# A change to a kernel

A Trainium2 kernel in raw Bass. Each change is traced through the code before it is run; then its result is given, and at the end why.

## The inputs

From the reference program:

~~~python
kernel_name = 'mk_gnn_preln_d1_gnn_r64_127d04'
~~~

The reference program's inputs, by name, type and shape:

~~~text
x: float32 [100000, 128]
src: int32 [25000]
dst: int32 [25000]
edge_weight: float32 [25000]
L0_gnn_W1: float32 [128, 256]
L0_gnn_b1: float32 [256]
L0_gnn_Wrel2: float32 [256, 256]
L0_gnn_brel2: float32 [256]
L0_gnn_Wroot2: float32 [256, 256]
L0_gnn_Wrel3: float32 [256, 128]
L0_gnn_brel3: float32 [128]
L0_gnn_Wroot3: float32 [256, 128]
L0_gnn_g0: float32 [128]
L0_gnn_be0: float32 [128]
L0_gnn_g1: float32 [256]
L0_gnn_be1: float32 [256]
L0_gnn_g2: float32 [256]
L0_gnn_be2: float32 [256]
L0_gnn_g3: float32 [128]
L0_gnn_be3: float32 [128]
~~~

## The kernel

This version passes the check below. Parts that the changes do not touch are left out, as marked.

~~~python
from contextlib import ExitStack
import concourse.bass as bass
from concourse import mybir
FP = mybir.dt.float32
FR = mybir.dt.float32r
BF = mybir.dt.bfloat16
I32 = mybir.dt.int32
U8 = mybir.dt.uint8
ALU = mybir.AluOpType
ACT = mybir.ActivationFunctionType
AXIS = mybir.AxisListType
P = 128
C = 128
TC = C + 2
G = 8
W = P * G
EG = 4
CW = P * EG
CH = W // CW
NS = 4
LS = 8
ES = 2
PS = 125
FIRST_TILES, FIRST_EDGES, AT_TILE = 88, 40, 92
RSQRT_SEED = 0x5f3759df
EPS = 1e-5
NODES, EDGES = 100000, 25000
PAIR = 2 * W
TILES, CHUNKS = -(-NODES // W), -(-EDGES // CW)
MASK = -3.0e38
# ... lines 31 to 34 left out
class Phase:
# ... lines 36 to 39 left out
    def sb(self, name, shape, dt=FP):
        return self.memory.enter_context(self.nc.sbuf_tensor(f"{self.name}_{name}", shape, dt))
    def pb(self, name, banks):
        return self.memory.enter_context(self.nc.psum_tensor(f"{self.name}_{name}", [128, banks, 512], FP))
    def sem(self, name):
        s = self.memory.enter_context(self.nc.semaphore(f"{self.name}_{name}"))
        self.sems.append(s)
        return s
    def slots(self, name, n):
        return [self.sem(f"{name}{j}") for j in range(n)]
    def start(self):
        self.ctx = self.nc.Block()
        return self.ctx.__enter__()
    def __exit__(self, kind, *rest):
        if kind is None:
            self.ctx.__exit__(None, None, None)
            if self.sems:
                with self.nc.Block() as block:
                    @block.gpsimd
                    def _(pool):
                        for first, past in runs(sorted(s.num for s in self.sems)):
                            pool.sem_clear(range(first, past))
# ... lines 62 to 65 left out
def wait_use(eng, sem, i, per=1, upto=None, base=0):
    if isinstance(i, int) and i < 0:
        return
    eng.wait_ge(sem, i * per + (base + (per if upto is None else upto)))
# ... lines 70 to 101 left out
def side_by_side(ph, rounds, works, total=None, last={}, tail=1):
    block = ph.start()
# ... lines 104 to 113 left out
    def _(sp):
        run(sp, "sync")
    @block.gpsimd
    def _(pool):
        run(pool, "gpsimd")
    @block.scalar
    def _(act):
        run(act, "scalar")
    @block.tensor
    def _(pe):
        run(pe, "tensor")
    @block.vector
    def _(dve):
        run(dve, "vector")
def before(i, j, d, slots):
    return i - (d - j + slots - 1) // slots if d > j else i, (j - d) % slots
def order_of(slots, total, moves):
    order = list(range(total))
    for _ in range(moves):
        last = order[:slots]
        order = order[slots:] + [last[p % slots] for p in range(total - slots, total)]
    return order
def build(nc, x, src, dst, ew, prm, out):
    N, E = x.shape[0], src.shape[0]
    NT, EC = TILES, CHUNKS
    NP, EP = NT * W, EC * CW
    DI = -(-NT // NS)
    LI = -(-NT // LS)
    ET, TS = EP // P, E // PS
    TB = -(-ET // 128)
    TR = ET // TB
# ... lines 145 to 151 left out
    BN = NT * CH + EC
    def dram(name, shape, dt=FP):
        return nc.dram_tensor(name, shape, dt, kind="Internal").ap()
    h0 = dram("h0_rows", (N + EP, TC))
# ... lines 156 to 160 left out
    tab = [None] + [dram(f"agg_rows{n}", (EP + P, k * C)) for n, k in ((1, 1), (2, 2))]
    r_same = dram("row_same", (EP,), U8)
    r_ew = dram("row_weight", (EP,))
    r_isrc = dram("row_inv_deg_src", (EP,))
    r_rs = dram("row_rsqrt_deg_dst", (E,))
    r_neg_edge = dram("row_neg_edge", (EP,), BF)
    r_out = dram("row_out_node", (E,), I32)
# ... lines 168 to 174 left out
    with keep:
        def sb(name, shape, dt=FP):
            return keep.enter_context(nc.sbuf_tensor(name, shape, dt))
        ident = sb("ident", [128, 128])
# ... lines 179 to 192 left out
        out_c = sb("out_cols", [P, ET], I32)
        ew_c = sb("weight_cols", [P, ET])
        tiles_first = sb("tiles_first", [1, 2, EC], I32)
        zeros_c = sb("zeros_c", [128, 1])
        no_edge_row = sb("no_edge_row", [P, 1, 1])
        neg_share = sb("neg_share_of_dst", [128, 1])
# ... lines 199 to 207 left out
        dst_c, inv_c = middle_sb("dst_cols", [P, ET], I32), middle_sb("inv_deg_src_cols", [P, ET])
        front = middle.enter_context(ExitStack())
        def front_sb(name, shape, dt=FP):
            return front.enter_context(nc.sbuf_tensor(name, shape, dt))
        wroot[2], wfold[1] = front_sb("wroot2", [C, 2, H1]), front_sb("w1_fold", [C, 1, H1])
        moments = front_sb("moments0", [C, TC])
        tiles_norm = front_sb("tiles_norm", [1, 4, EC], I32)
        mval = front_sb("map_values", [P, ET, 2])
        src_c = front_sb("src_cols", [P, ET], I32)
        gathered = {key: [keep.enter_context(nc.semaphore(f"sw_{key}{j}")) for j in range(n)]
# ... lines 218 to 235 stand in the diff
            pad_b, pad_m = ph.sb("pad_zero", [1, EP - E], U8), ph.sb("pad_mask", [1, EP - E], BF)
# ... lines 237 to 253 stand in the diff
                sp.dma_start(w_b[:, :], flat(ew)).then_inc(edge_in, 16)
                sp.wait_ge(fill, 2)
                sp.dma_start(dp_b[0:1, 1:TS], dst[0:TS - 1].rearrange("(a t) -> a t", a=1)).then_inc(edge_in, 16)
# ... lines 257 to 311 stand in the diff
                pool.memset(zeros_c[:, :], 0.0).then_inc(cst, 1)
# ... lines 313 to 401 stand in the diff
            xt, ho = ph.sb("ln_x", [P, LS, G, C]), ph.sb("ln_ho", [P, LS, G, TC])
            bs = ph.sb("ln_bs", [P, LS, G, 6])
            rs, nb, df, d2 = (ph.sb(f"ln_{n}", [P, LS, G]) for n in ("rstd", "nbias", "dif", "dif2"))
# ... lines 405 to 414 stand in the diff
                    sp.dma_start(tile_of(h0, k), ho[0:held(k), j, :, :]).then_inc(stored[j], 16)
# ... lines 416 to 423 stand in the diff
                    wait_use(dve, got[j], i, 16)
                    for g in range(G):
                        ins = dve.bn_stats(bs[:, j, g, :], xt[:, j, g, :])
                        if g == G - 1:
                            ins.then_inc(mom[j], 1)
                        if between:
                            between(2 * g)
                            between(2 * g + 1)
                def pair_steps(a):
                    part = slice(a, a + 2)
                    at = lambda t: t[:, part, :]
                    bits = lambda t: t[:, part, :].bitcast(I32)
                    both = lambda n: bs[:, part, :, n::3]
                    y, t = at(rs), at(nt)
                    todo = [
                        lambda: [dve.tensor_reduce(at(sm), both(1), AXIS.X, ALU.add),
                                 dve.tensor_reduce(at(q), both(2), AXIS.X, ALU.add)],
                        lambda: [dve.tensor_scalar(at(nm), at(sm), -0.5, None, ALU.mult),
                                 dve.tensor_scalar(at(q), at(q), 1.0 / C, EPS, ALU.mult, ALU.add),
# ... lines 443 to 456 left out
                def scales(i, j):
                    todo = pair_steps(j) if j % 2 == 0 else []
                    last = len(todo) - 1
                    def step_(n):
                        if n > last:
# ... lines 462 to 464 left out
                            wait_use(dve, mom[j + 1], i)
                            wait_use(dve, hn[j], i - 1)
                            wait_use(dve, hn[j + 1], i - 1)
                        else:
                            wait_use(dve, step[j], i, last, n)
                        todo[n]()[-1].then_inc(step[j] if n < last else nrm[j], 1)
                    i2, j2 = (i + 1 if j + 2 >= LS else i), (j + 2) % LS
                    if isinstance(i2, int) and i2 * LS + j2 >= NT:
                        for n in range(len(todo)):
# ... lines 474 to 485 stand in the diff
                    wait_use(act, stored[j], i - 1, 16)
                    wait_use(act, summed[j], i - 1)
                    for g in range(G):
                        ins = act.activation(ho[:, j, g, 0:C], xt[:, j, g, :], ACT.Relu, bias=nb[:, j, g:g + 1], scale=rs[:, j, g:g + 1])
# ... lines 490 to 498 stand in the diff
                        ins = pe.matmul(ps[:, 0, 0:TC], ho[0:rows, j, g, 0:C], ho[0:rows, j, g, :],
                                        start=first and g == 0, stop=final and g == G - 1, skip_group_check=True)
                    ins.then_inc(summed[j], 1)
                return LS, [(3, gram)], None
            return dict(sync=sync, vector=vector, scalar=scalar, tensor=tensor)
        def gated(pool, table, g, per, parts):
            counts = [pool.value_load(table[0:1, row, g:g + 1], min_val=1, max_val=most) for row, (most, _) in enumerate(parts)]
# ... lines 506 to 514 stand in the diff
                            gated(pool, tiles_norm, t // EG, 16, ((LI, stored[0:2]), (LI - 1, stored[2:4]), (LI - 1, stored[4:6]), (LI - 1, stored[6:8])))
                            pool.sem_inc(gate, 1)
                        rows = P if t < ET - 1 else LAST
                        pool.indirect_dma_start(h0[:, :], bass.IndirectOffsetOnAxis(ap=out_c[0:rows, t:t + 1], axis=0),
                                                mval[0:rows, t, :], None, element_offset=C).then_inc(sem, 16)
                    pool.wait_ge(sem, 16 * ET)
                return LS, [], end
            return dict(gpsimd=gpsimd)
        def dense_group(i, j, c):
            tile = i * NS + j
            return tile * CH + c + (EC if isinstance(i, int) and tile >= FIRST_TILES else 0)
        def first_groups(dve, ph, st, per, blocks, st_d):
            G0 = FIRST_TILES * CH + FIRST_EDGES
            s, mv = ph.sem("first_steps"), ph.sb("first_mv", [C, blocks, 2])
            def aggregate():
# ... lines 530 to 538 left out
                dve.tensor_scalar(one[:, :, :, 0], wide(0), 0.0, float(G0 * CW // 2), ALU.mult, ALU.add).then_inc(s, 1)
                dve.tensor_copy(one[:, :, :, 1], wide(0)).then_inc(s, 1)
                dve.tensor_scalar(one[:, :, :, 2], wide(1), float(G0 * CW // 2), None, ALU.mult).then_inc(s, 1)
                dve.wait_ge(s, blocks + 3)
            return aggregate
        def dense_rows(ph, ps, st_d):
            got, flag, msk, tu, ev, mm, rl, st, sto = (ph.slots(f"dn_{n}", NS) for n in (
                "in", "flag", "masked", "turned", "column", "product", "relu", "stat", "stored"))
            gate = ph.sem("dn_gate")
# ... lines 548 to 552 left out
            def sync(sp):
                def load(i, j):
                    k = i * NS + j
                    wait_use(sp, tu[j], i - 1, CH)
                    sp.dma_start(ht[:, j, :, :], tile_of(h0, order[k] if isinstance(i, int) else k + 3 * NS, NP)).then_inc(got[j], 16)
# ... lines 558 to 563 left out
                def end():
                    for j in range(NS):
                        sp.wait_ge(sto[j], 16 * uses(NS, j, NT - NS))
                        sp.wait_ge(kept[j], 16)
                return NS, [(0, load), (6, store)], end
            def tensor(pe):
# ... lines 570 to 582 left out
                def turn(c):
                    def columns(i, j):
# ... lines 585 to 593 left out
            def scalar(act):
                def column(c):
                    def evict(i, j):
                        wait_use(act, tu[j], i, CH, c + 1)
                        i2, j2 = before(i, j, 2, NS)
                        wait_use(act, mm[j2], i2, per)
                        act.activation(hc[:, j % 2, c * CW:(c + 1) * CW], ps[:, c, 0:CW], ACT.Copy).then_inc(ev[j], 1)
                    return evict
                def relu(m):
                    def evict(i, j):
# ... lines 604 to 606 left out
                        for c in range(CH):
                            u = m * CH + c
                            wait_use(act, mm[j], i, per, u + 1)
                            act.activation(ho[:, j, m, c * CW:(c + 1) * CW], ps[:, 2 + u % 2, 0:CW],
                                           ACT.Relu, bias=bfold[1][:, m:m + 1]).then_inc(rl[j], 1)
                    return evict
                return NS, [(4, column(0)), (5, relu(0)), (4, column(1)), (5, relu(1))], None
            def vector(dve):
                def mask(i, j):
                    wait_use(dve, got[j], i, 16)
                    dve.tensor_scalar(fl[:, j, :, :], ht[:, j, :, C:C + 1], float(EP), None, ALU.is_ge).then_inc(flag[j], 1)
# ... lines 618 to 628 left out
                def end():
                    for j in range(NS):
                        dve.wait_ge(st[j], per * uses(NS, j))
                return NS, [(2, mask), (6, statistics)], end
            return dict(sync=sync, tensor=tensor, scalar=scalar, vector=vector)
        def edge_rows(ph, ps, st_d):
# ... lines 635 to 637 left out
            gate, gate_c, gate_d, gate_l, z0 = (ph.sem(f"ed_{x}") for x in ("gate", "gate_coefficients", "gate_stat", "gate_load", "zero_set"))
# ... lines 639 to 641 left out
            xs, ms, se, xd = (ph.sb(f"ed_{n}", [C, ES, CW]) for n in ("src", "message", "sum", "dst"))
# ... lines 643 to 655 left out
            def gpsimd(pool):
                def end():
# ... lines 658 to 669 left out
            def sync(sp):
                def load(i, j):
# ... lines 672 to 675 left out
                    sp.dma_start(ss[:, j, :], line(r_same, k)).then_inc(in_s[j], 16)
                    sp.dma_start(mk[0:1, j, :], by_chunk(r_neg_edge)[k]).then_inc(in_m[j], 16)
# ... lines 678 to 689 left out
                def end():
                    for j in range(ES):
                        for s in (sto_h, sto_t, sto_d):
                            sp.wait_ge(s[j], 16 * uses(ES, j))
                return HALVES, [(3, chunk(load, 0)), (5, chunk(store_src, 0)), (8, chunk(store_table, 0)), (8, chunk(store_dst, 1))], end
            def tensor(pe):
# ... lines 696 to 712 left out
                def dst(i, j):
# ... lines 714 to 737 left out
            def scalar(act):
                def columns(i, j, part):
# ... lines 740 to 758 left out
            def vector(dve):
# ... lines 760 to 798 left out
                def end():
                    for j in range(ES):
                        dve.wait_ge(st_d[j], 2 * uses(ES, j))
                        dve.wait_ge(used[j], uses(ES, j))
# ... lines 803 to 806 left out
        def dense_layer(ph, n, kb, mb, h_in, h_out, ps, st_d, ho=None):
# ... lines 808 to 839 left out
                def end():
                    for j in range(NS):
                        sp.wait_ge(sto[j], 16 * uses(NS, j, NT - NS))
                        sp.wait_ge(kept[j], 16)
# ... lines 844 to 903 left out
                def end():
                    for j in range(NS):
                        dve.wait_ge(st[j], per * uses(NS, j))
# ... lines 907 to 915 left out
        def edge_layer(ph, n, ps, slots, st_d):
# ... lines 917 to 986 left out
                def end():
                    for j in range(slots):
                        if n == 2 or j == 1:
                            sp.wait_ge(sto_d[j], 16 * uses(slots, j))
                        if n == 2:
                            for s in (sto_t, sto_s):
                                sp.wait_ge(s[j], 16 * uses(slots, j))
# ... lines 994 to 996 left out
            def gpsimd(pool):
                def end():
                    for k in range(EC):
                        i, j = divmod(k, slots)
                        wait_use(pool, tu[j], i - 1, ks)
                        pool.sem_inc(gate, 1)
                        for g in range(EG):
                            t = k * EG + g
                            pool.indirect_dma_start(tg[:, j, g, :], None, tab[n - 1][:, :],
                                                    bass.IndirectOffsetOnAxis(ap=pos_c[:, t:t + 1], axis=0)).then_inc(gat[j], 16)
                return slots, [], end
# ... lines 1008 to 1100 left out
            def vector(dve):
# ... lines 1102 to 1152 left out
                def end():
                    for j in range(slots):
                        dve.wait_ge(st_d[j], mb * uses(slots, j))
# ... lines 1156 to 1238 left out
        def fold(ph, n, blocks, groups, weight, folded, b_in, b_out, ps=None):
# ... lines 1240 to 1243 left out
            s, pd = ph.sem("fold_steps"), ph.sem("fold_bias")
# ... lines 1245 to 1247 left out
            if n == 1:
                turned, inv_rows, inv_out = ph.sem("fold_turned"), ph.sb("fold_inv_rows", [TR, TB, P]), ph.sem("fold_inv_out")
                evicted = ph.sem("fold_evicted")
            def scalar(act):
                if n == 1:
                    act.wait_ge(turned, TB)
                    for b in range(TB):
                        act.activation(inv_rows[:, b, :], ps[0:TR, 4, b * P:(b + 1) * P], ACT.Copy).then_inc(evicted, 1)
                    act.wait_ge(evicted, TB)
                    act.dma_start(r_isrc.rearrange("(b t p) -> t b p", b=TB, p=P), inv_rows[:, :, :]).then_inc(inv_out, 16)
                    act.wait_ge(inv_out, 16)
            def vector(dve):
                done = [0]
                def link(ins):
                    done[0] += 1
                    ins.then_inc(s, 1)
                    dve.wait_ge(s, done[0])
                if n == 0:
# ... lines 1266 to 1268 left out
                    dve.tensor_scalar(t1[:, :], moments[:, C + 1:TC], 1.0 / N, None, ALU.mult).then_inc(s, 1)
                    done[0] += 1
                else:
# ... lines 1272 to 1274 left out
                    dve.wait_ge(s, done[0])
# ... lines 1276 to 1284 left out
                dve.wait_ge(s, done[0])
                link(dve.tensor_tensor(t3[:, :], t1[:, :], t1[:, :], ALU.mult))
                link(dve.tensor_tensor(t2[:, :], t2[:, :], t3[:, :], ALU.subtract))
                dve.wait_ge(s, done[0])
# ... lines 1289 to 1320 left out
            def tensor(pe):
                if n == 1:
                    pe.wait_ge(s, 1)
                    for b in range(TB):
                        pe.transpose(ps[0:TR, 4, b * P:(b + 1) * P], inv_c[:, b * TR:(b + 1) * TR], ident[:, :]).then_inc(turned, 1)
# ... lines 1326 to 1340 left out
        def output(ph, name, slots, groups, bank0, ps):
# ... lines 1342 to 1347 left out
            sto, gate = dense_stored, ph.sem(f"{name}_gate")
# ... lines 1349 to 1353 left out
            def sync(sp):
# ... lines 1355 to 1367 left out
                def end():
                    for j in range(slots):
                        sp.wait_ge(sto[j], 16 * uses(slots, j))
                return slots, [(head, load)] + ([(head + slots - 1, store)] if dense else []), end if dense else None
            def gpsimd(pool):
                def end():
                    for k in range(EC):
                        pool.wait_ge(sm[k % slots], k // slots + 1)
                        gated(pool, tiles_first, k, 16, ((DI, dense_stored[0:2]), (DI - 1, dense_stored[2:4])))
                        pool.sem_inc(gate, 1)
                        for t in range(k * EG, (k + 1) * EG):
                            rows = P if t < ET - 1 else LAST
                            pool.indirect_dma_start(out[:, :], bass.IndirectOffsetOnAxis(ap=out_c[0:rows, t:t + 1], axis=0),
                                                    (rows_even, rows_odd)[k % ES][0:rows, k // ES, t % EG, :], None, compute_op=ALU.add).then_inc(gathered["out"][0], 16)
                    pool.wait_ge(gathered["out"][0], 16 * ET)
                return slots, [], None if dense else end
            def scalar(act):
                def affine(i, j):
                    from_sb = not dense and j == 0
                    if from_sb:
                        wait_use(act, tr[j], i - 1, banks)
                    elif not held_over(i):
                        wait_use(act, got[j], i - dense, 16)
                    act.activation(hi[:, j, :], rows_even[:, i, :, :].rearrange("c g w -> c (g w)") if from_sb else hi[:, j, :], ACT.Identity,
                                   bias=(sft[3] if dense else above_quiet)[:, 0:1], scale=sca[3][:, 0:1]).then_inc(aff[j], 1)
                return slots, [(head, affine)], None
# ... lines 1394 to 1404 left out
            def vector(dve):
                def add(i, j):
# ... lines 1407 to 1409 left out
                    for b in range(banks):
                        wait_use(dve, tr[j], i, banks, b + 1)
                        part = slice(b * gb, (b + 1) * gb)
                        rows = ot[:, j, part, :] if dense else (rows_even, rows_odd)[j][:, i, :, :]
                        turned = ps[0:P, bank0 + (j % 2) * banks + b, 0:gb * C].rearrange("p (g c) -> p g c", g=gb)
                        if dense:
                            ins = dve.tensor_tensor(rows, turned, xt[:, j, part, :], ALU.add)
                        else:
                            ins = dve.tensor_copy(rows, turned)
                        ins.then_inc(sm[j], 1)
                return slots, [(head, add)], None
# ... lines 1421 to 1427 stand in the diff
            st_d = ph.slots("ed_dst_stat", ES)
            edges, edges_turn = edge_rows(ph, ps, st_d)
            side_by_side(ph, DI, [edges, dense_rows(ph, ps, st_d), edges_turn],
                         last=fold(ph, 1, 2, BN, wroot[2], wfold[2], bias[2], bfold[2], ps), tail=NS)
        front.close()
        with Phase(nc, "l2") as ph:
            ps = ph.pb("ps", 8)
            st_d = ph.slots("ed_dst_stat", ES)
            edges, edges_top, edges_rest = edge_layer(ph, 2, ps, ES, st_d)
            side_by_side(ph, DI, [edges, edges_top, dense_layer(ph, 2, 2, 2, h1, h2, ps, st_d), edges_rest],
                         last=fold(ph, 2, 2, BN, wroot[3], wfold[3], bias[3], bfold[3], ps))
# ... lines 1439 to 1441 left out
        rows_even = sb("rows_dst_even", [P, -(-EC // ES), EG, C])
        with Phase(nc, "l3") as ph:
            ps = ph.pb("ps", 8)
            st_d = ph.slots("ed_dst_stat", ES)
            side_by_side(ph, DI, [edge_layer(ph, 3, ps, ES, st_d), dense_layer(ph, 3, 2, 1, h2, h3, ps, st_d, ho_keep)],
                         last=fold(ph, 3, 1, BN, None, None, None, None))
# ... lines 1448 to 1468 left out
~~~

## The check

Each version is built for the chip and then run in the instruction-level simulator with its race detector on. The run must end, and the outputs must be finite and agree with the reference within bounds. A version can fail by a data race, a semaphore race, a deadlock, NaN or inf, wrong values, a read of memory that it has not written, or a refusal by the build. The simulator fills memory that was never written with NaN and refuses most reads of bytes that still belong to an earlier tile. The race detector takes semaphore waits and drains, with what follows from them, as order. Queue order serves between TensorE's matmuls and transposes, except in the row-tile case below; on another engine it does not order a compute instruction's write after an earlier compute instruction's read, whatever the distance. It also counts as data races, when nothing orders them, two engines on one PSUM bank and 32-partition quadrant, reads included; two matmuls from different row tiles of one tiling mode into one bank and quadrant; and two Pool instructions in which different Q7 cores both read or both write the same 16 partitions, the cores being counted from each operand's start partition. A wait on an engine's compute instruction covers its earlier compute instructions. Most reads of SBUF or PSUM bytes last written under another tensor's name are refused, padding included.

## Change 1, to the kernel above

~~~diff
--- before.py
+++ after.py
@@ -218,18 +218,20 @@
                     for key, n in (("map", 1), ("rows", ES), ("out", 1))}
         stood = [0] * ES
         STEPS, CONSTANTS = 28, 12
-        with Phase(nc, "setup") as ph:
+        def prepare_edges(ph):
             wl, cst = ph.sem("weights_in"), ph.sem("constants")
             edge_in, fill = ph.sem("edges_in"), ph.sem("filled")
             ds, ps_, ob = ph.sem("dve_steps"), ph.sem("pe_steps"), ph.sem("rows_out")
-            last_in, compared = ph.sem("last_nodes_in"), ph.sem("compared")
+            last_in, compared, warmed = ph.sem("last_nodes_in"), ph.sem("compared"), ph.sem("warmed")
+            blanked, rows_in, rows_ready, turned = (ph.sem(n) for n in ("blanked", "rows_in", "rows_ready", "turned"))
+            counted, rows_back, columns = ph.sem("counted"), ph.sem("rows_back"), ph.sem("columns")
             d_b, dp_b, dn_b = (ph.sb(n, [PS, TS], I32) for n in ("dst_b", "dst_prev", "dst_next"))
             w_b = ph.sb("ew_b", [PS, TS])
             pos_i, pos_t = ph.sb("pos_i", [PS, TS], I32), ph.sb("pos_t", [P, ET], I32)
             same, zeros, pa, sc, last = (ph.sb(n, [PS, TS]) for n in ("same", "zeros", "prefix_all", "segsum", "last"))
             arow, brow, crow = ph.sb("arow", [1, PS]), ph.sb("brow", [1, PS]), ph.sb("crow", [1, PS + 1])
-            carry, last_sum = ph.sb("carry", [PS, 1]), ph.sb("last_sum", [PS, 1])
-            pos_n, dif, deg, root, halves = (ph.sb(n, [PS, TS]) for n in ("pos_n", "dif", "degree", "rsqrt_degree", "halves"))
+            carry, last_sum, warm = ph.sb("carry", [PS, 1]), ph.sb("last_sum", [PS, 1]), ph.sb("warm", [128, 1])
+            pos_n, dif, deg, root, halves = (ph.sb(n, [PS, TS]) for n in ("pos_n", "edge_dif", "degree", "rsqrt_degree", "edge_halves"))
             neg, same_row = ph.sb("neg_edge", [PS, TS], BF), ph.sb("same_row", [PS, TS], U8)
             sidx = ph.sb("out_node", [PS, TS], I32)
             own_zero_row = ph.sb("own_zero_row", [P, 1], I32)
@@ -237,17 +239,16 @@
             last_node, last_pair = ph.sb("last_node", [1, EC], I32), ph.sb("last_pair", [1, EC], I32)
             shares_first, shares_norm = ph.sb("shares_first", [1, 2, EC], I32), ph.sb("shares_norm", [1, 4, EC], I32)
             ones, zero_row = ph.sb("ones", [P, 128]), ph.sb("zero_row", [P, 2 * TC])
-            pst, pst2, pst3, pst4 = ph.pb("ps", 1), ph.pb("ps2", 1), ph.pb("ps3", 1), ph.pb("ps4", 5)
+            small, pst4 = ph.pb("edge_ps", 1), ph.pb("edge_rows_ps", 3)
+            pst, pst2, pst3 = small[:, 0, 0:128], small[:, 0, 128:256], small[:, 0, 256:257]
+            column = lambda n: pst4[0:P, n // 2, n % 2 * 256:n % 2 * 256 + ET]
             rows_i, rows_f = ph.sb("rows_i", [TR, 3, TB, P], I32), ph.sb("rows_f", [TR, 5, TB, P])
-            blanked, rows_in, rows_ready, turned = (ph.sem(n) for n in ("blanked", "rows_in", "rows_ready", "turned"))
-            counted, rows_back = ph.sem("counted"), ph.sem("rows_back")
-            block = ph.start()
+            WEIGHTS = 16
             def rows_of(eng, to, row, done):
                 eng.dma_start(to[:, 0, :], row[0:TR * P].rearrange("(t p) -> t p", p=P)).then_inc(done, 16)
                 eng.dma_start(to[0:TR - 1, 1, :], row[TR * P:(ET - 1) * P].rearrange("(t p) -> t p", p=P)).then_inc(done, 16)
                 eng.dma_start(to[TR - 1:TR, 1, 0:LAST], row[(ET - 1) * P:E].rearrange("(t p) -> t p", t=1)).then_inc(done, 16)
-            @block.sync
-            def _(sp):
+            def sync(sp):
                 flat = lambda r: r[0:E].rearrange("(p t) -> p t", t=TS)
                 pad = lambda r: r[E:EP].rearrange("(o t) -> o t", o=1)
                 sp.dma_start(d_b[:, :], flat(dst)).then_inc(edge_in, 16)
@@ -257,55 +258,64 @@
                 sp.dma_start(dp_b[1:PS, :], dst[TS - 1:E - 1].rearrange("(p t) -> p t", t=TS)).then_inc(edge_in, 16)
                 sp.dma_start(dn_b[0:PS - 1, :], dst[1:E - TS + 1].rearrange("(p t) -> p t", t=TS)).then_inc(edge_in, 16)
                 sp.dma_start(dn_b[PS - 1:PS, 0:TS - 1], dst[E - TS + 1:E].rearrange("(a t) -> a t", a=1)).then_inc(edge_in, 16)
-                sp.wait_ge(blanked, 2)
-                rows_of(sp, rows_i[:, 0, :, :], src, rows_in)
-                rows_of(sp, rows_i[:, 1, :, :], dst, rows_in)
-                rows_of(sp, rows_f[:, 2, :, :], ew, rows_in)
-                sp.dma_start(last_node[:, 0:EC - 1], dst[0:(EC - 1) * CW].rearrange("(o g e) -> o g e", o=1, g=EC - 1)[:, :, CW - 1],
-                             allow_slow_non_contiguous=True).then_inc(last_in, 16)
-                sp.dma_start(last_node[:, EC - 1:EC], dst[E - 1:E].rearrange("(o t) -> o t", o=1)).then_inc(last_in, 16)
-                sp.wait_ge(ds, STEPS)
-                sp.dma_start(flat(r_rs), root[:, :]).then_inc(ob, 16)
-                sp.dma_start(flat(r_out), sidx[:, :]).then_inc(ob, 16)
-                sp.wait_ge(ob, 32)
-                rows_of(sp, rows_i[:, 2, :, :], r_out, rows_back)
-                rows_of(sp, rows_f[:, 4, :, :], r_rs, rows_back)
-                sp.dma_start(flat(r_same), same_row[:, :]).then_inc(ob, 16)
-                sp.dma_start(flat(r_neg_edge), neg[:, :]).then_inc(ob, 16)
-                sp.dma_start(flat(r_ew), w_b[:, :]).then_inc(ob, 16)
-                sp.wait_ge(cst, CONSTANTS)
-                sp.dma_start(pad(r_same), pad_b[:, :]).then_inc(ob, 16)
-                sp.dma_start(pad(r_neg_edge), pad_m[:, :]).then_inc(ob, 16)
-                sp.dma_start(pad(r_ew), zero_row[0:1, 0:EP - E]).then_inc(ob, 16)
-                for n in (1, 2):
-                    sp.dma_start(tab[n][EP:EP + P, :], zero_row[:, 0:n * C]).then_inc(ob, 16)
-                sp.dma_start(h0[N:N + 2 * P, :].rearrange("(p a) c -> p (a c)", a=2), zero_row[:, :]).then_inc(ob, 16)
-                sp.dma_start(h0[N + 2 * P:NP, :], zero_row[0:NP - N - 2 * P, 0:TC]).then_inc(ob, 16)
-                sp.wait_ge(rows_back, 16 * 6)
-                sp.wait_ge(ob, 16 * 12)
-            @block.scalar
-            def _(act):
+                def behind_load(tile):
+                    if tile == 5:
+                        sp.wait_ge(blanked, 2)
+                        rows_of(sp, rows_i[:, 0, :, :], src, rows_in)
+                        rows_of(sp, rows_i[:, 1, :, :], dst, rows_in)
+                        rows_of(sp, rows_f[:, 2, :, :], ew, rows_in)
+                        sp.dma_start(last_node[:, 0:EC - 1], dst[0:(EC - 1) * CW].rearrange("(o g e) -> o g e", o=1, g=EC - 1)[:, :, CW - 1],
+                                     allow_slow_non_contiguous=True).then_inc(last_in, 16)
+                        sp.dma_start(last_node[:, EC - 1:EC], dst[E - 1:E].rearrange("(o t) -> o t", o=1)).then_inc(last_in, 16)
+                    if tile == 6:
+                        sp.wait_ge(cst, CONSTANTS)
+                        sp.dma_start(pad(r_same), pad_b[:, :]).then_inc(ob, 16)
+                        sp.dma_start(pad(r_neg_edge), pad_m[:, :]).then_inc(ob, 16)
+                        sp.dma_start(pad(r_ew), zero_row[0:1, 0:EP - E]).then_inc(ob, 16)
+                        sp.wait_ge(edge_in, 16 * 6)
+                        sp.dma_start(flat(r_ew), w_b[:, :]).then_inc(ob, 16)
+                    if tile == 7:
+                        for n in (1, 2):
+                            sp.dma_start(tab[n][EP:EP + P, :], zero_row[:, 0:n * C]).then_inc(ob, 16)
+                        sp.dma_start(h0[N:N + 2 * P, :].rearrange("(p a) c -> p (a c)", a=2), zero_row[:, :]).then_inc(ob, 16)
+                        sp.dma_start(h0[N + 2 * P:NP, :], zero_row[0:NP - N - 2 * P, 0:TC]).then_inc(ob, 16)
+                    if tile == 10:
+                        sp.wait_ge(ds, STEPS)
+                        sp.dma_start(flat(r_rs), root[:, :]).then_inc(ob, 16)
+                        sp.dma_start(flat(r_out), sidx[:, :]).then_inc(ob, 16)
+                    if tile == 11:
+                        sp.wait_ge(ob, 16 * 10)
+                        rows_of(sp, rows_i[:, 2, :, :], r_out, rows_back)
+                        rows_of(sp, rows_f[:, 4, :, :], r_rs, rows_back)
+                        sp.dma_start(flat(r_same), same_row[:, :]).then_inc(ob, 16)
+                        sp.dma_start(flat(r_neg_edge), neg[:, :]).then_inc(ob, 16)
+                def end():
+                    sp.wait_ge(rows_back, 16 * 6)
+                    sp.wait_ge(ob, 16 * 12)
+                return behind_load, end
+            def scalar(act):
                 act.dma_start(w1[:, 0, :], prm["W1"]).then_inc(wl, 16)
                 for t, name in ((wroot[2], "Wroot2"), (wroot[3], "Wroot3"), (wrel[2], "Wrel2"), (wrel[3], "Wrel3")):
                     act.dma_start(t[:, :, :], prm[name].rearrange("(k p) n -> p k n", p=C)).then_inc(wl, 16)
                 vectors = [(bias[1], "b1"), (bias[2], "brel2"), (bias[3], "brel3")]
                 vectors += [(gam[n], f"g{n}") for n in range(4)] + [(bet[n], f"be{n}") for n in range(4)]
+                assert 5 + len(vectors) == WEIGHTS
                 for t, name in vectors:
                     act.dma_start(t[:, :], prm[name].rearrange("(k p) -> p k", p=C), allow_slow_non_contiguous=True).then_inc(wl, 16)
-                act.wait_ge(wl, 16 * (5 + len(vectors)))
-            @block.gpsimd
-            def _(pool):
+                act.wait_ge(cst, CONSTANTS)
+                act.activation(warm[:, :], zeros_c[:, :], ACT.Relu).then_inc(warmed, 1)
+            def gpsimd(pool):
                 pool.memset(dp_b[:, :], -1).then_inc(fill, 1)
                 pool.memset(dn_b[:, :], -1).then_inc(fill, 1)
+                pool.iota(own_zero_row[:, :], pattern=[[0, 1]], base=EP, channel_multiplier=1).then_inc(cst, 1)
                 pool.memset(rows_i[:, :, :, :], 0).then_inc(blanked, 1)
                 pool.memset(rows_f[:, :, :, :], 0.0).then_inc(blanked, 1)
                 pool.memset(ident[:, :], 0.0).then_inc(cst, 1)
                 pool.iota(pos_i[:, :], pattern=[[1, TS]], base=0, channel_multiplier=TS).then_inc(cst, 1)
-                pool.wait_ge(cst, 1)
+                pool.wait_ge(cst, 2)
                 pool.affine_select(out=ident[:, :], in_=ident[:, :], compare_op=ALU.not_equal, fill=1.0,
                                    base=0, pattern=[[-1, 128]], channel_multiplier=1).then_inc(cst, 1)
                 pool.iota(pos_t[:, :].rearrange("p (k g) -> p k g", g=EG), pattern=[[CW, EC], [1, EG]], base=0, channel_multiplier=EG).then_inc(cst, 1)
-                pool.iota(own_zero_row[:, :], pattern=[[0, 1]], base=EP, channel_multiplier=1).then_inc(cst, 1)
                 pool.memset(ones_row[:, :], 1.0).then_inc(cst, 1)
                 pool.memset(mask_rows[:, :, :], 0.0).then_inc(cst, 1)
                 pool.memset(ones[:, :], 1.0).then_inc(cst, 1)
@@ -313,89 +323,118 @@
                 pool.memset(zero_row[:, :], 0.0).then_inc(cst, 1)
                 pool.memset(pad_b[:, :], 0).then_inc(cst, 1)
                 pool.memset(pad_m[:, :], MASK).then_inc(cst, 1)
-            @block.tensor
-            def _(pe):
+                pool.wait_ge(columns, 6)
+            def tensor(pe):
                 pe.wait_ge(cst, CONSTANTS)
-                pe.wait_ge(ds, 4)
-                pe.matmul(pst[0:1, 0, 0:PS], pa[:, TS - 1:TS], ident[0:PS, 0:PS], start=True, stop=True).then_inc(ps_, 1)
-                pe.matmul(pst2[0:1, 0, 0:PS], sc[:, TS - 1:TS], ident[0:PS, 0:PS], start=True, stop=True).then_inc(ps_, 1)
-                pe.wait_ge(ds, 7)
-                pe.matmul(pst3[0:PS, 0, 0:1], crow[0:1, 0:PS], ident[0:1, 0:1], start=True, stop=True).then_inc(ps_, 1)
-                pe.wait_ge(counted, 1)
-                pe.matmul(pst[0:128, 0, 0:1], ones[0:PS, :], last_sum[:, :], start=True, stop=True).then_inc(ps_, 1)
-                for n, ready in ((0, 1), (1, 1), (2, 1), (3, 2), (4, 2)):
+                pe.wait_ge(ds, 5)
+                pe.matmul(pst[0:1, 0:PS], pa[:, TS - 1:TS], ident[0:PS, 0:PS], start=True, stop=True).then_inc(ps_, 1)
+                pe.matmul(pst2[0:1, 0:PS], sc[:, TS - 1:TS], ident[0:PS, 0:PS], start=True, stop=True).then_inc(ps_, 1)
+                pe.wait_ge(ds, 8)
+                pe.matmul(pst3[0:PS, 0:1], crow[0:1, 0:PS], ident[0:1, 0:1], start=True, stop=True).then_inc(ps_, 1)
+                def turn_rows(n, ready):
                     pe.wait_ge(rows_ready, ready)
                     for b in range(TB):
-                        ins = pe.transpose(pst4[0:P, n, b * TR:(b + 1) * TR], rows_f[:, n, b, :], ident[0:TR, 0:TR])
+                        ins = pe.transpose(column(n)[:, b * TR:(b + 1) * TR], rows_f[:, n, b, :], ident[0:TR, 0:TR])
                     ins.then_inc(turned, 1)
-            @block.vector
-            def _(dve):
+                def before_gram(tile):
+                    if tile == 6:
+                        pe.wait_ge(counted, 1)
+                        pe.matmul(pst[0:128, 0:1], ones[0:PS, :], last_sum[:, :], start=True, stop=True).then_inc(ps_, 1)
+                        for n in range(3):
+                            turn_rows(n, 1)
+                    if tile == 10:
+                        for n in (3, 4):
+                            turn_rows(n, 2)
+                return before_gram
+            def vector(dve):
                 done = [0]
                 def link(ins):
                     done[0] += 1
                     ins.then_inc(ds, 1)
                     dve.wait_ge(ds, done[0])
                 link(dve.memset(zeros[:, :], 0.0))
-                dve.wait_ge(edge_in, 16 * 6)
-                link(dve.tensor_tensor(same[:, :], d_b[:, :], dp_b[:, :], ALU.is_equal))
-                link(dve.tensor_tensor_scan(pa[:, :], same[:, :], zeros[:, :], 1.0, ALU.mult, ALU.add))
-                link(dve.tensor_tensor_scan(sc[:, :], same[:, :], w_b[:, :], 0.0, ALU.mult, ALU.add))
-                dve.memset(crow[:, :], 0.0).then_inc(ds, 1)
-                done[0] += 1
-                dve.wait_ge(ps_, 2)
-                dve.tensor_copy(arow[:, :], pst[0:1, 0, 0:PS])
-                link(dve.tensor_copy(brow[:, :], pst2[0:1, 0, 0:PS]))
-                link(dve.tensor_tensor_scan(crow[:, 1:PS + 1], arow[:, :], brow[:, :], 0.0, ALU.mult, ALU.add))
-                dve.wait_ge(ps_, 3)
-                link(dve.tensor_copy(carry[:, :], pst3[0:PS, 0, 0:1]))
-                dve.tensor_tensor_scan(dif[:, :], same[:, :], w_b[:, :], carry[:, 0:1], ALU.mult, ALU.add).then_inc(fill, 1)
-                dve.wait_ge(fill, 3)
-                link(dve.tensor_scalar(deg[:, :], dif[:, :], 1.0, None, ALU.add))
-                link(dve.tensor_scalar(root[:, :].bitcast(I32), deg[:, :].bitcast(I32), 1, None, ALU.logical_shift_right))
-                link(dve.tensor_scalar(root[:, :].bitcast(I32), root[:, :].bitcast(I32), -1, RSQRT_SEED, ALU.mult, ALU.add))
-                for _ in range(3):
+                dve.wait_ge(cst, 1)
+                link(dve.tensor_copy(no_edge_row[:, 0, :], own_zero_row[:, :]))
+                def newton():
                     link(dve.scalar_tensor_tensor(halves[:, :], root[:, :], -0.5, deg[:, :], ALU.mult, ALU.mult))
                     link(dve.tensor_tensor(halves[:, :], halves[:, :], root[:, :], ALU.mult))
                     link(dve.scalar_tensor_tensor(root[:, :], halves[:, :], 1.5, root[:, :], ALU.add, ALU.mult))
-                link(dve.tensor_copy(same_row[:, :], same[:, :]))
-                link(dve.tensor_tensor(last[:, :], d_b[:, :], dn_b[:, :], ALU.not_equal))
-                dve.wait_ge(cst, CONSTANTS)
-                link(dve.tensor_copy(no_edge_row[:, 0, :], own_zero_row[:, :]))
-                link(dve.tensor_scalar(pos_n[:, :], pos_i[:, :], float(N), None, ALU.add))
-                link(dve.tensor_tensor(dif[:, :], d_b[:, :], pos_n[:, :], ALU.subtract))
-                link(dve.tensor_tensor(dif[:, :], dif[:, :], last[:, :], ALU.mult))
-                link(dve.tensor_tensor(sidx[:, :], dif[:, :], pos_n[:, :], ALU.add))
-                link(dve.tensor_scalar(neg[:, :], last[:, :], -MASK, MASK, ALU.mult, ALU.add))
-                assert done[0] == STEPS
-                dve.tensor_copy(mval[:, :, 0], pos_t[:, :])
-                dve.tensor_reduce(last_sum[:, :], last[:, :], AXIS.X, ALU.add).then_inc(counted, 1)
-                dve.wait_ge(rows_in, 16 * 9)
-                dve.tensor_copy(rows_f[:, 0:2, :, :], rows_i[:, 0:2, :, :]).then_inc(rows_ready, 1)
-                dve.wait_ge(ps_, 4)
-                dve.tensor_scalar(neg_share[:, :], pst[0:128, 0, 0:1], float(NP - N), -1.0 / N, ALU.add, ALU.mult).then_inc(counted, 1)
-                dve.wait_ge(last_in, 32)
-                link(dve.tensor_scalar(last_pair[:, :], last_node[:, :], PAIR.bit_length() - 1, None, ALU.logical_shift_right))
-                for n in range(2):
-                    dve.tensor_scalar(shares_first[:, n, :], last_pair[:, :], 1, 2 - n, ALU.mult, ALU.add).then_inc(compared, 1)
-                for n in range(4):
-                    dve.tensor_scalar(shares_norm[:, n, :], last_pair[:, :], 1, 4 - n, ALU.mult, ALU.add).then_inc(compared, 1)
-                dve.wait_ge(compared, 6)
-                dve.tensor_scalar(shares_first[:, :, :], shares_first[:, :, :], 1, None, ALU.logical_shift_right).then_inc(compared, 1)
-                dve.tensor_scalar(shares_norm[:, :, :], shares_norm[:, :, :], 2, None, ALU.logical_shift_right).then_inc(compared, 1)
-                dve.wait_ge(compared, 8)
-                dve.tensor_scalar(tiles_first[:, :, :], shares_first[:, :, :], 1, None, ALU.max).then_inc(compared, 1)
-                dve.tensor_scalar(tiles_norm[:, :, :], shares_norm[:, :, :], 1, None, ALU.max).then_inc(compared, 1)
-                dve.wait_ge(compared, 10)
-                for n, t in enumerate((src_c[:, :], dst_c[:, :], ew_c[:, :], out_c[:, :], mval[:, :, 1])):
-                    if n == 3:
+                def behind_scales(tile):
+                    if tile == 0:
+                        dve.wait_ge(edge_in, 16 * 6)
+                        link(dve.tensor_tensor(same[:, :], d_b[:, :], dp_b[:, :], ALU.is_equal))
+                        link(dve.tensor_tensor_scan(pa[:, :], same[:, :], zeros[:, :], 1.0, ALU.mult, ALU.add))
+                        link(dve.tensor_tensor_scan(sc[:, :], same[:, :], w_b[:, :], 0.0, ALU.mult, ALU.add))
+                    if tile == 1:
+                        dve.memset(crow[:, :], 0.0).then_inc(ds, 1)
+                        done[0] += 1
+                        dve.wait_ge(ps_, 2)
+                        dve.tensor_copy(arow[:, :], pst[0:1, 0:PS])
+                        link(dve.tensor_copy(brow[:, :], pst2[0:1, 0:PS]))
+                        link(dve.tensor_tensor_scan(crow[:, 1:PS + 1], arow[:, :], brow[:, :], 0.0, ALU.mult, ALU.add))
+                    if tile == 2:
+                        dve.wait_ge(ps_, 3)
+                        link(dve.tensor_copy(carry[:, :], pst3[0:PS, 0:1]))
+                        dve.tensor_tensor_scan(dif[:, :], same[:, :], w_b[:, :], carry[:, 0:1], ALU.mult, ALU.add).then_inc(fill, 1)
+                        dve.wait_ge(fill, 3)
+                        link(dve.tensor_scalar(deg[:, :], dif[:, :], 1.0, None, ALU.add))
+                    if tile == 3:
+                        link(dve.tensor_scalar(root[:, :].bitcast(I32), deg[:, :].bitcast(I32), 1, None, ALU.logical_shift_right))
+                        link(dve.tensor_scalar(root[:, :].bitcast(I32), root[:, :].bitcast(I32), -1, RSQRT_SEED, ALU.mult, ALU.add))
+                    if 3 <= tile < 6:
+                        newton()
+                    if tile == 6:
+                        link(dve.tensor_copy(same_row[:, :], same[:, :]))
+                        link(dve.tensor_tensor(last[:, :], d_b[:, :], dn_b[:, :], ALU.not_equal))
+                        dve.wait_ge(cst, CONSTANTS)
+                        link(dve.tensor_scalar(pos_n[:, :], pos_i[:, :], float(N), None, ALU.add))
+                        dve.tensor_reduce(last_sum[:, :], last[:, :], AXIS.X, ALU.add).then_inc(counted, 1)
+                        dve.wait_ge(rows_in, 16 * 9)
+                        dve.tensor_copy(rows_f[:, 0:2, :, :], rows_i[:, 0:2, :, :]).then_inc(rows_ready, 1)
+                    if tile == 7:
+                        link(dve.tensor_tensor(dif[:, :], d_b[:, :], pos_n[:, :], ALU.subtract))
+                        link(dve.tensor_tensor(dif[:, :], dif[:, :], last[:, :], ALU.mult))
+                        link(dve.tensor_tensor(sidx[:, :], dif[:, :], pos_n[:, :], ALU.add))
+                        link(dve.tensor_scalar(neg[:, :], last[:, :], -MASK, MASK, ALU.mult, ALU.add))
+                        assert done[0] == STEPS
+                    if tile == 8:
+                        dve.tensor_copy(mval[:, :, 0], pos_t[:, :]).then_inc(columns, 1)
+                        dve.wait_ge(ps_, 4)
+                        dve.tensor_scalar(neg_share[:, :], pst[0:128, 0:1], float(NP - N), -1.0 / N, ALU.add, ALU.mult).then_inc(counted, 1)
+                        for n, t in enumerate((src_c[:, :], dst_c[:, :], ew_c[:, :])):
+                            dve.wait_ge(turned, n + 1 + (n == 0))
+                            dve.tensor_copy(t, column(n)).then_inc(columns, 1)
+                    if tile == 9:
+                        dve.wait_ge(last_in, 32)
+                        link(dve.tensor_scalar(last_pair[:, :], last_node[:, :], PAIR.bit_length() - 1, None, ALU.logical_shift_right))
+                        for n in range(2):
+                            dve.tensor_scalar(shares_first[:, n, :], last_pair[:, :], 1, 2 - n, ALU.mult, ALU.add).then_inc(compared, 1)
+                        for n in range(4):
+                            dve.tensor_scalar(shares_norm[:, n, :], last_pair[:, :], 1, 4 - n, ALU.mult, ALU.add).then_inc(compared, 1)
+                        dve.wait_ge(compared, 6)
+                        dve.tensor_scalar(shares_first[:, :, :], shares_first[:, :, :], 1, None, ALU.logical_shift_right).then_inc(compared, 1)
+                        dve.tensor_scalar(shares_norm[:, :, :], shares_norm[:, :, :], 2, None, ALU.logical_shift_right).then_inc(compared, 1)
+                        dve.wait_ge(compared, 8)
+                        dve.tensor_scalar(tiles_first[:, :, :], shares_first[:, :, :], 1, None, ALU.max).then_inc(compared, 1)
+                        dve.tensor_scalar(tiles_norm[:, :, :], shares_norm[:, :, :], 1, None, ALU.max).then_inc(compared, 1)
+                        dve.wait_ge(compared, 10)
+                    if tile == 11:
                         dve.wait_ge(rows_back, 16 * 6)
                         dve.tensor_copy(rows_f[:, 3, :, :], rows_i[:, 2, :, :]).then_inc(rows_ready, 1)
-                    dve.wait_ge(turned, n + 1)
-                    dve.tensor_copy(t, pst4[0:P, n, 0:ET])
+                    if tile == 12:
+                        for n, t in ((3, out_c[:, :]), (4, mval[:, :, 1])):
+                            dve.wait_ge(turned, n + 1)
+                            dve.tensor_copy(t, column(n)).then_inc(columns, 1)
+                def end():
+                    dve.wait_ge(columns, 6)
+                    dve.wait_ge(counted, 2)
+                    dve.wait_ge(wl, 16 * WEIGHTS)
+                return behind_scales, end
+            return dict(sync=sync, scalar=scalar, gpsimd=gpsimd, tensor=tensor, vector=vector)
         by_chunk = lambda row: row.rearrange("(k o w) -> k o w", o=1, w=CW)
         def line(row, k):
             return by_chunk(row)[k].broadcast_to([C, CW])
-        def norm_rows(ph, stored):
+        def norm_rows(ph, stored, edges):
             got, mom, nrm, hn = (ph.slots(f"ln_{n}", LS) for n in ("rows", "moments", "scales", "normalised"))
             step, summed = ph.slots("ln_step", LS), ph.slots("ln_summed", LS)
             preset, kept = ph.sem("ln_preset"), ph.sem("ln_kept")
@@ -405,10 +444,13 @@
             ps, small = ph.pb("ln_ps", 1), ph.pb("ln_small", 1)
             sm, q, dp, ve, nm, ry, nt = (small[:, 0, n * LS * G:(n + 1) * LS * G].rearrange("p (s g) -> p s g", s=LS) for n in range(7))
             def sync(sp):
+                behind_load, prepared = edges["sync"](sp)
                 def load(i, j):
                     wait_use(sp, hn[j], i - 1)
                     k = i * LS + j
                     sp.dma_start(xt[0:held(k), j, :, :], tile_of(x, k)).then_inc(got[j], 16)
+                    if isinstance(k, int):
+                        behind_load(k)
                 def store(i, j):
                     wait_use(sp, hn[j], i)
                     k = i * LS + j
@@ -416,8 +458,10 @@
                 def end():
                     for j in range(LS):
                         sp.wait_ge(stored[j], 16 * uses(LS, j, NT))
+                    prepared()
                 return LS, [(0, load), (6, store)], end
             def vector(dve):
+                behind_scales, prepared = edges["vector"](dve)
                 dve.tensor_copy(ho.rearrange("p s g c -> p (s g) c")[:, :, C:C + 1], no_edge_row.broadcast_to([P, LS * G, 1])).then_inc(preset, 1)
                 dve.memset(ho[:, :, :, C + 1:TC], 1.0).then_inc(preset, 1)
                 def moments_of(i, j, between=None):
@@ -474,12 +518,16 @@
                             step_(n)
                     else:
                         moments_of(i2, j2, step_)
+                    if isinstance(i, int):
+                        behind_scales(i * LS + j)
                 def end():
                     dve.wait_ge(summed[(NT - 1) % LS], uses(LS, (NT - 1) % LS, NT))
                     dve.tensor_copy(moments[:, :], ps[:, 0, 0:TC]).then_inc(kept, 1)
                     dve.wait_ge(kept, 1)
+                    prepared()
                 return LS, [(0, first_moments), (2, scales)], end
             def scalar(act):
+                edges["scalar"](act)
                 act.wait_ge(preset, 2)
                 def normalise(i, j):
                     wait_use(act, nrm[j - j % 2], i)
@@ -490,9 +538,12 @@
                     ins.then_inc(hn[j], 1)
                 return LS, [(2, normalise)], None
             def tensor(pe):
+                before_gram = edges["tensor"](pe)
                 def gram(i, j):
+                    k = i * LS + j
+                    if isinstance(k, int):
+                        before_gram(k)
                     wait_use(pe, hn[j], i)
-                    k = i * LS + j
                     rows = held(k)
                     first, final = isinstance(k, int) and k == 0, isinstance(k, int) and k == NT - 1
                     for g in range(G):
@@ -506,9 +557,10 @@
             for count, (_, slots) in zip(counts, parts):
                 for s in slots:
                     pool.wait_ge(s, count * per)
-        def map_scatter(ph, stored):
+        def map_scatter(ph, stored, edges):
             gate, sem = ph.sem("ms_gate"), gathered["map"][0]
             def gpsimd(pool):
+                edges["gpsimd"](pool)
                 def end():
                     for t in range(ET):
                         if t % EG == 0:
@@ -1421,7 +1473,8 @@
             return dict(sync=sync, gpsimd=gpsimd, scalar=scalar, tensor=tensor, vector=vector)
         with Phase(nc, "norm") as ph:
             stored = ph.slots("ln_stored", LS)
-            side_by_side(ph, LI, [norm_rows(ph, stored), map_scatter(ph, stored)], NT,
+            edges = prepare_edges(ph)
+            side_by_side(ph, LI, [norm_rows(ph, stored, edges), map_scatter(ph, stored, edges)], NT,
                          fold(ph, 0, 1, 0, w1, wfold[1], bias[1], bfold[1], ph.pb("fold_ps", 2)))
         with Phase(nc, "l1") as ph:
             ps = ph.pb("ps", 8)
~~~

### Trace

1. The hunks, in the diff's order.
 - `with Phase(nc, "setup")` becomes `prepare_edges(ph)`. It adds semaphores `warmed` and `columns` and buffer `warm`, and renames two buffers `edge_dif` and `edge_halves`.
 - PSUM: four tensors of 8 banks become `edge_ps` (1 bank, holding `pst`, `pst2`, `pst3`) and `edge_rows_ps` (3 banks, two columns per bank).
 - Sync: the DMAs are spread over `behind_load(5, 6, 7, 10, 11)`.
 - Scalar: the `wl` wait goes away; a `warm` activation is added.
 - Pool: the `own_zero_row` iota moves up, `wait_ge(cst, 2)` replaces 1, and a final `columns` wait is added.
 - Tensor: preamble, then `before_gram(6, 10)`.
 - Vector: preamble, then `behind_scales(0..12)`, then `end`.
 - `norm_rows` and `map_scatter` call these, and the `norm` phase now holds everything.

2. Sizes. NT = 98, LS = 8, LI = 13, EC = 49, EP = 25088, ET = 196, TB = 2, TR = 98, TS = 200. The hooks fire only for integer rounds. The lines that set how many first rounds are integers are left out. The hooks reach tile 12, so the second round must be static: scales 12 is at step 14 and gram 10 at step 13. No printed line contradicts that, and the verdict does not rest on guessing otherwise.

3. PSUM space: `edge_ps` 1 + `edge_rows_ps` 3 + `ln_ps` 1 + `ln_small` 1 + `fold_ps` 2 = 8 banks. This is exactly the 8 that exist. A column is 196 floats wide at offset 0 or 256, ending at 452, inside 512.

4. SBUF growth: the norm buffers are `xt` 32768, `ho` 33280, `bs` 1536 and four of 256 bytes. The edge buffers add about 27 KB (fifteen or so rows of 800 bytes, `rows_i` 3072, `rows_f` 5120). That is near 96 KB, before kept tensors whose full sizes are left out. Later phases also carry `rows_even` at 51200 bytes. Nothing shows a total near 208 KiB.

5. `ds` counts. zeros 1, `no_edge_row` 2, same 3, pa 4, sc 5: PE `wait_ge(ds, 5)` fits. `crow` memset 6, `brow` 7, scan 8: PE `wait_ge(ds, 8)` fits. carry 9, deg 10, root 11 and 12, three `newton()` calls to 21, `same_row` 22, last 23, `pos_n` 24, then 25, 26, 27, 28. The assertion at tile 7 holds.

6. `cst` counts. `own_zero_row` 1, `ident` memset 2, `pos_i` 3, affine 4, `pos_t` 5, `ones_row` 6, `mask_rows` 7, `ones` 8, `zeros_c` 9, `zero_row` 10, `pad_b` 11, `pad_m` 12. Does `wait_ge(cst, 1)` on Vector cover `own_zero_row`? It is now the first increment, so yes. Pool's wait for 2 covers the `ident` memset before `affine_select`. `zeros_c` is written before `warm` reads it, by the wait for 12.

7. Shared bank `edge_ps`. Can PE write it while Vector reads? `pst` and `pst2` are written, and Vector reads them after `ps_` 2. PE writes `pst3` only after ds 8, past `arow` and `brow`. Vector reads `pst3` after `ps_` 3. PE writes `pst` again after `counted` 1, a later Vector instruction. The `pst2` matmul with `start=True` clears bits over the bank, but the Trainium skill's PSUM page says the data stays, and nothing accumulates here. The bank is clean.

8. Row columns. Columns 0 and 1 lie in bank 0. Does Vector read column 0 while PE writes column 1? The wait is `n + 1 + (n == 0)`: 2, 2, 3, so both are turned first. Column 2 is in bank 1 and is read after 3. Column 3 shares bank 1, but PE writes it after `rows_ready` 2, which Vector issues at tile 11, after tile 8's copy. Column 4 is in bank 2, so reading column 3 after `turned` 4 meets no PE write. Closed.

9. Gram's accumulation stays open across `before_gram(6)` and `(10)`. Those matmuls and transposes use banks of `edge_ps` and `edge_rows_ps`; gram uses `ln_ps`. A start clears bits only in its own bank, so the sums survive.

10. `ob` counts. Tile 6 issues 3 pads and `r_ew`: 4. Tile 7 issues two `tab` and two `h0`: 8. Tile 10 issues two: 10. `wait_ge(ob, 16 * 10)` is thus full completion before `r_out` and `r_rs` are read back. Tile 11 adds two, and `end` waits for 12. `edge_in` has six DMAs, and `w_b` is stored after all six.

11. Does the scatter into `h0` race with the zeroing of `h0[N:NP]`? Those DMAs were issued at tile 7 and are counted in the 160. Sync then issues the `rows_back` DMAs, Vector waits `rows_back` 96 and later raises `columns` to 6, and Pool waits for 6. That orders them. The dense stores end at row N, since the last tile holds 672 rows.

12. `columns`: `mval` 0 gives 1, three columns 4, two more 6. `tiles_norm` is written at tile 9, before the last two, and Vector waited `compared` 10. Pool's `value_load` is covered too.

13. Deadlock, sync against Vector. Sync after load 10 waits ds 28, reached in `behind_scales(7)` at step 9. That needs loads up to 9 (issued), `rows_in` (issued at tile 5), `cst`, and `ps_` 2 and 3 from PE's preamble. Load 9 needs `hn[1]`, from scales 0. There is no cycle.

14. Vector against PE. Tile 8 waits `ps_` 4 and `turned` 2 and 3. PE reaches `before_gram(6)` after grams 0 to 5, whose scales are done by step 6, and finds `counted` 1 and `rows_ready` 1 from tile 6. Tile 11 waits `rows_back`, issued after load 11. Vector needs loads to 13 there, whose slots need only round-0 `hn`. PE stands at `before_gram(10)` until `rows_ready` 2. Meanwhile normalise 8 and 9 need `summed[0]` and `[1]` of round 0, already given. Store 8 at step 14 needs `hn[0]` of round 1, fed by scales 8 and gram 0. Then `turned` 4 and 5 release tile 12, which releases Pool. The chain moves.

15. Buffers read by PE. `rows_f` 0:2 is copied by Vector after `rows_in`, 3 after `rows_back`; 2 and 4 come by DMA, whose completion Vector awaits before `rows_ready`. The tail of the last row was blanked before the DMAs by `blanked` 2. In-place reuse of `dif` at tile 7 follows linked reads.

16. Weights. The removed scalar `wl` wait is replaced by `dve.wait_ge(wl, 16 * WEIGHTS)` in `end`; 5 + 11 = 16. The fold reads `w1`, and its printed Vector steps raise `s` afterwards. Fold's PE lines for n = 0 are left out. `warmed` has no waiter, which harms nothing in the printed lines.

17. Weighing: no printed line gives a fault. The riskiest new access is the transposes into banks that Vector also reads, closed by `dve.wait_ge(turned, n + 1 + (n == 0))` and `rows_ready` 2. The remaining doubt is the unseen number of static rounds and fold's unseen PE waits. The forecast is a pass.

Verdict before the run: it passes the check (chance of passing: 77 in 100).

### Result

The version passed the check. It also gave the right result on a Trainium2 chip.

## Why change 1 passed

A near version failed with a data race:

~~~text
RaceCondition: Single-core race (core 0)
READ(norm_ew_b) without proper synchronization with prior op WRITE(norm_ew_b) that updates norm_edges_in to 32, but this READ only waited on norm_edges_in >= 0. Both are SDMA packets (numbered per (queue, engine) ring, over the whole run, in the order their producers registered them): prior is packets on HWDGE queue of SP (qSPDynamicHW) engines 0,1,2,3,4 (#1 on engine 0); current is packets on HWDGE queue of SP (qSPDynamicHW) engines 0,1,2,3,4 (#27 on engine 0): same ring (engine 0), but no packet from #1 up to (not including) #27 carries DMB, and a bit on the later packet itself orders nothin [cut]
[cut]
~~~

From that version to this one:

~~~diff
--- before.py
+++ after.py
@@ -273,4 +273,5 @@
                         sp.dma_start(pad(r_neg_edge), pad_m[:, :]).then_inc(ob, 16)
                         sp.dma_start(pad(r_ew), zero_row[0:1, 0:EP - E]).then_inc(ob, 16)
+                        sp.wait_ge(edge_in, 16 * 6)
                         sp.dma_start(flat(r_ew), w_b[:, :]).then_inc(ob, 16)
                     if tile == 7:
~~~

The easiest place to break was the weight store, `sp.dma_start(flat(r_ew), w_b[:, :])`. Before the change it stood behind `sp.wait_ge(ds, STEPS)`, and Vector had already passed `dve.wait_ge(edge_in, 16 * 6)`, so the load of `w_b` was ordered through Vector. The change moves the store to `tile == 6`. There Sync has waited only on `fill`, `blanked` and `cst`, all raised by Pool by then, and round-0 loads wait on nothing. `sp.wait_ge(edge_in, 16 * 6)` restores the order. Six loads raise `edge_in`, so 96 means that all have landed.

The near version lacks only that line. Its message names the pair: a write of `norm_ew_b` that takes `norm_edges_in` to 32, and a read that waited for >= 0, both on SP's HWDGE queue. The deciding rule is in the Trainium skill's DMA page: a DMA that reads what an earlier DMA wrote is not ordered after it by sharing its engine or queue, and must wait for the first's completion semaphore. The message agrees: same ring, no barrier.

The other moved reads keep their waits. `r_out` and `r_rs` are read back after `sp.wait_ge(ob, 16 * 10)`, which counts 4 + 4 + 2 stores. The newly shared row bank gets `dve.wait_ge(turned, n + 1 + (n == 0))`, where the old code waited for `n + 1`.

The trace in hindsight. The forecast was right. Step 10 decided it: six loads on `edge_in`, with `w_b` stored after all six. It closed the real risk in one clause, without naming the lost protection of `ds`, while step 17 ranked the shared row banks as riskiest. Recounts agree: `ds` 28, `cst` 12, `ob` 10 then 12, `columns` 6, weights 5 + 11 = 16, PSUM 8 banks. Step 2 inferred a static second round from the hooks reaching tile 12, with the lines that set it left out, step 4 left the SBUF total open, and step 16 left fold's PE lines open. The pass shows that the build fits and that the simulator found no fault there; the chip run gave the right result.

To carry over. When a DMA store is moved ahead of a wait on a compute engine, check whether that wait was what ordered the load of the same buffer, since the same DMA queue does not; the store then needs another wait that covers the load, such as its own wait on the load's full completion count.
